# A change to a kernel

A Trainium2 kernel in raw Bass. Each change is traced through the code before it is run; then its result is given, and at the end why.

## The inputs

From the reference program:

~~~python
kernel_name = 'mk_cond_seq_d2_seqx_r4_4bc551'
~~~

The reference program's inputs, by name, type and shape:

~~~text
x: float32 [2, 1024, 288]
cond_1152: float32 [2, 288]
L0_cond_W_qkv: float32 [288, 864]
L0_cond_b_qkv: float32 [864]
L0_cond_W_proj: float32 [288, 288]
L0_cond_b_proj: float32 [288]
L0_cond_W_fc1: float32 [288, 1152]
L0_cond_b_fc1: float32 [1152]
L0_cond_W_fc2: float32 [1152, 288]
L0_cond_b_fc2: float32 [288]
L0_cond_W_ada: float32 [288, 1728]
L0_cond_b_ada: float32 [1728]
L1_cond_qkv_w: float32 [288, 864]
L1_cond_qkv_b: float32 [864]
L1_cond_proj_w: float32 [288, 288]
L1_cond_proj_b: float32 [288]
L1_cond_fc1_w: float32 [288, 1152]
L1_cond_fc1_b: float32 [1152]
L1_cond_fc2_w: float32 [1152, 288]
L1_cond_fc2_b: float32 [288]
L1_cond_ada_w: float32 [288, 1728]
L1_cond_ada_b: float32 [1728]
~~~

## The kernel

This version passes the check below. Parts that the changes do not touch are left out, as marked.

~~~python
from contextlib import ExitStack
import concourse.bass as bass
from concourse import mybir
F32 = mybir.dt.float32
F16 = mybir.dt.float16
BF16 = mybir.dt.bfloat16
ALU = mybir.AluOpType
ACT = mybir.ActivationFunctionType
AX = mybir.AxisListType
P = 128
B, L, C = 2, 1024, 288
H, D = 16, 18
FF = 4 * C
NT = B * L // P
TB = L // P
KB = 2
R = C - KB * P
EPS = 1e-6
HS, WS = 16.0, 64.0
UN = 1.0 / (HS * WS)
HG = 4
NG = B * H // HG
PARTS = 6
MR = 96
MROWS = 3 * HG
SK = PARTS * D + MROWS
KT = L // P
QC = 2
FT = FF // P
VW = 32
NW_QKV, NW_FC1, NW_FC2 = 3 * C, FF, C
def hidden_blocks_kernel(nc, x, cond, qkv_w, qkv_b, proj_w, proj_b, fc1_w, fc1_b, fc2_w, fc2_b,
                         ada_w, ada_b, identity, ones_rows, lo_rows, max_rows, zeros, out):
    gelus = [ACT.Gelu_apprx_tanh, ACT.Gelu]
    with ExitStack() as ctx:
        def sb(name, shape, dt=F32):
            return ctx.enter_context(nc.sbuf_tensor(name, shape, dt))
        def sem(name):
            return ctx.enter_context(nc.semaphore(name))
        x_sb = sb("x_sb", [P, NT, C])
        qk_sb = sb("qk_sb", [P, NT, 2 * C])
        v_sb = sb("v_sb", [P, NT, H, D + 1])
        stacks = sb("stacks", [P, 2, 2, HG, L], BF16)
        stage = sb("stage", [P, 2, TB, HG, SK], BF16)
        resid = sb("resid", [P, TB, HG * D])
        v_group = sb("v_group", [P, 2, KT, HG, VW])
        probs = sb("probs", [P, 2, HG, 512])
        w_qkv = sb("w_qkv", [P, 5, NW_QKV], F16)
# ... lines 49 to 51 left out
        w_raw = sb("w_raw", [P, FF])
        w_mask = sb("w_mask", [P, FF], F16)
        ada = sb("ada", [P, B, 6, C])
        o_cols = sb("o_cols", [P, QC, 512])
        fc2_bias = sb("fc2_bias", [P, C])
        ident = sb("ident", [P, P])
# ... lines 58 to 62 left out
        lo_row = sb("lo_row", [P, 1])
# ... lines 64 to 83 left out
        hT = [free[:, 6 * C + 320 * i:6 * C + 320 * (i + 1)].bitcast(F16).rearrange("p (k n) -> p k n", k=5)
# ... lines 85 to 89 left out
        free2 = stacks[:].rearrange("p a m h n -> p (a m h n)")
        h2T = free2[:, 0:2560].bitcast(F16).rearrange("p (k n) -> p k n", k=5)
        gs = free2[:, 2560:2560 + 2 * FT * 512].bitcast(F16).rearrange("p (f s n) -> p f s n", f=FT, s=2)
        g_sb = [free2[:, 11776 + 1024 * i:11776 + 1024 * (i + 1)].bitcast(F32) for i in range(2)]
        free3 = qk_sb[:].rearrange("p t n -> p (t n)")
        ada_w_sb = free3[0:96, 0:3 * 6 * C].rearrange("p (k n) -> p k n", k=3)
        ada_b_sb = free3[:, 3 * 6 * C:4 * 6 * C]
# ... lines 97 to 116 stand in the diff
                                                      sem("rstd_ready"))
        xn_done = [sem(f"xn_done{i}") for i in range(3)]
        xs_done = [sem(f"xs_done{i}") for i in range(3)]
        h_ready = [sem(f"h_ready{i}") for i in range(3)]
        hi_ready = [sem(f"hi_ready{i}") for i in range(3)]
        lo_ready = [sem(f"lo_ready{i}") for i in range(3)]
        turned = [sem(f"turned{i}") for i in range(3)]
        hT_ready = [sem(f"hT_ready{i}") for i in range(3)]
        qkv_mm, qk_ready, v_ready = sem("qkv_mm"), sem("qk_ready"), sem("v_ready")
        part_step, vg_ready = sem("part_step"), sem("vg_ready")
        stack_turned, stack_ready = sem("stack_turned"), sem("stack_ready")
        max_mm, max_done, neg_done, split_done = (sem("max_mm"), sem("max_done"), sem("neg_done"),
                                                  sem("split_done"))
        parts_ready, max_turned, max_row = sem("parts_ready"), sem("max_turned"), sem("max_row")
        scores_ready, probs_ready, pv_done = sem("scores_ready"), sem("probs_ready"), sem("pv_done")
        o_copied, o_turned, recip_done, o_ready = (sem("o_copied"), sem("o_turned"), sem("recip_done"),
                                                   sem("o_ready"))
        proj_mm, proj_y, x_mid = sem("proj_mm"), sem("proj_y"), sem("x_mid")
        fc1_mm, g_ready, g_hi, g_split = sem("fc1_mm"), sem("g_ready"), sem("g_hi"), sem("g_split")
        fc2_mm, fc2_y, fc2_g, x_new = sem("fc2_mm"), sem("fc2_y"), sem("fc2_g"), sem("x_new")
        out_done = sem("out_done")
        N_CONST = 8
        CONSTS = 16 * 4
        FULL, MIXED = 1, 6
        def weight_jobs(l):
            jobs = []
            for w, b, dst, n, done in ((qkv_w[l], qkv_b[l], w_qkv, NW_QKV, (qkv_mm, NT * l)),
# ... lines 144 to 147 left out
                src = [(slice(R * i, R * i + R), w[KB * P:C, :]) for i in range(3)]
                src += [(slice(3 * R + i, 3 * R + i + 1), b.rearrange("(a n) -> a n", a=1)) for i in range(2)]
                src += [(slice(3 * R + 2, P), zeros[0:R - 2, 0:n])]
                jobs.append((src, n, dst[:, 4, :], None, done))
            fc2_v = fc2_w[l].rearrange("(f p) n -> p f n", p=P)
            for f0, f1 in ((0, 4), (4, 8), (8, 9)):
                n = (f1 - f0) * C
                jobs.append(([(slice(0, P), fc2_v[:, f0:f1, :])], n,
                             w_fc2[:, 0, f0:f1, :].rearrange("p f n -> p (f n)"),
                             w_fc2[:, 1, f0:f1, :].rearrange("p f n -> p (f n)"), (fc2_mm, NT * l)))
            return jobs
# ... lines 159 to 164 stand in the diff
                if i == TB and j < 2:
                    side += [("T", 0, j + 2), ("T", 1, j + 2)]
                side.append(("S", j, i // 2, i % 2))
        SLOTS = 2 * KT
# ... lines 169 to 181 left out
        def _(sp):
            sp.dma_start(ident[:], identity).then_inc(const_in, 16)
            sp.dma_start(ones_raw[:], ones_rows).then_inc(const_in, 16)
            sp.dma_start(max_raw[:], max_rows).then_inc(const_in, 16)
            sp.dma_start(lo_row[:], lo_rows).then_inc(const_in, 16)
# ... lines 187 to 199 left out
            def load_weights(l, lo, hi):
                for i in range(lo, hi):
                    if NJ * l + i:
                        sp.wait_ge(w_ready, NJ * l + i)
                    for rows, src in JOBS[l][i][0]:
                        n = JOBS[l][i][1]
                        dst = w_raw[rows, 0:n]
                        if len(src.shape) == 3:
                            dst = dst.rearrange("p (f n) -> p f n", n=C)
                        sp.dma_start(dst, src).then_inc(w_in, 16)
# ... lines 210 to 221 left out
            for b in range(B):
                for t in range(TB):
                    sp.wait_ge(head_o, TB * b + t + 1)
                    sp.dma_start(turned_out[b, :, t * P:(t + 1) * P, :].rearrange("h p d -> p h d"),
                                 v_sb[:, TB * b + t, :, 0:D]).then_inc(o_stored, 16)
                sp.wait_ge(o_stored, 16 * TB * (b + 1))
                rows = turned_out[b].rearrange("h (a r) d -> (h a) (r d)", r=H).rearrange(
                    "(t p) (h d) -> p t h d", p=P, h=H)
                for t in range(TB):
                    sp.dma_start(v_sb[:, TB * b + t, :, 0:D], rows[:, t]).then_inc(o_loaded, 16)
            o_v = out.rearrange("b (t p) n -> p (b t) n", p=P)
            for c in range(4):
                sp.wait_ge(x_new, NT + 4 * c + 4)
                sp.dma_start(o_v[:, 4 * c:4 * c + 4, :], x_sb[:, 4 * c:4 * c + 4, :]).then_inc(out_done, 16)
            sp.wait_ge(out_done, 64)
# ... lines 237 to 243 stand in the diff
                pool.wait_ge(w_step, steps[0])
# ... lines 245 to 252 stand in the diff
                    chain(nc.gpsimd.tensor_copy(dst_hi, w_raw[:, 0:n]))
                    if dst_lo is None:
                        chain(nc.gpsimd.tensor_scalar(w_mask[:, 0:n], dst_hi, lo_row[:, 0:1], None, ALU.mult))
                        last = nc.gpsimd.tensor_tensor(dst_hi, w_raw[:, 0:n], w_mask[:, 0:n], ALU.subtract)
# ... lines 257 to 262 stand in the diff
                                        power[:], ALU.pow).then_inc(rstd_ready, 1)
            def cut_parts(src, m, order, n):
                st = stage[:, m].rearrange("p t h s -> p (t h) s")
                src4 = src.rearrange("p t (h d) -> p t h d", d=D)
                rs = resid[:].rearrange("p t (h d) -> p (t h) d", d=D)
                rs4 = resid[:].rearrange("p t (h d) -> p t h d", d=D)
                z4 = zero_col[:].unsqueeze(1).unsqueeze(1).to_broadcast([P, TB, HG, D])
                z3 = zero_col[:].unsqueeze(1).to_broadcast([P, TB * HG, D])
# ... lines 271 to 275 left out
                nc.gpsimd.tensor_tensor(rs4, src4, z4, ALU.add).then_inc(part_step, 1)
                pool.wait_ge(part_step, PSTEPS * n + 1)
                nc.gpsimd.tensor_tensor(at(first[0]), rs, z3, ALU.add).then_inc(part_step, 1)
                pool.wait_ge(part_step, PSTEPS * n + 2)
                nc.gpsimd.tensor_tensor(rs, rs, at(first[0]), ALU.subtract).then_inc(part_step, 1)
                pool.wait_ge(part_step, PSTEPS * n + 3)
                nc.gpsimd.tensor_tensor(at(first[1]), rs, z3, ALU.add).then_inc(part_step, 1)
                pool.wait_ge(part_step, PSTEPS * n + 4)
                last = nc.gpsimd.tensor_tensor(at(first[2]), rs, at(first[1]), ALU.subtract)
                for part in range(PARTS):
# ... lines 286 to 289 left out
                    for lo, hi in pieces:
                        zeros_in = zero_col[:].unsqueeze(1).to_broadcast([P, TB * HG, hi - lo])
                        last = nc.gpsimd.tensor_tensor(at(part, lo, hi), at(f, lo, hi), zeros_in, ALU.add)
                last.then_inc(part_step, 1)
            def group_parts(l, p, u, first_round):
                n = NG * l + 2 * p + u
                if first_round:
                    pool.wait_ge(qk_ready, NT * l + TB * (u + 1))
# ... lines 298 to 304 left out
                if first_round:
                    pool.wait_ge(v_ready, NT * l + TB * (u + 1))
                else:
                    pool.wait_ge(pv_done, SLOTS * (n - 1))
                nc.gpsimd.tensor_tensor(v_group[:, u, :, :, 0:D + 1],
                                        v_sb[:, TB * u:TB * (u + 1), bass.ds(p * HG, HG), :],
                                        zero_col[:].unsqueeze(1).unsqueeze(1).to_broadcast([P, TB, HG, D + 1]),
                                        ALU.add).then_inc(vg_ready, 1)
            chain(nc.gpsimd.memset(power[:], -0.5))
            chain(nc.gpsimd.memset(zero_col[:], 0.0))
# ... lines 315 to 321 stand in the diff
                        group_parts(l, 0, u, True)
                    with pool.Fori(1, HG) as p:
                        for u in range(2):
# ... lines 325 to 331 stand in the diff
                    nc.gpsimd.tensor_tensor(x_sb[:, t, :], x_sb[:, t, :], y_sb[:, t % 2, :],
                                            ALU.add).then_inc(x_mid, 1)
                add_projection(0)
                with pool.Fori(1, NT) as t:
# ... lines 336 to 340 left out
                def add_mlp(t):
                    n = NT * l + t
                    pool.wait_ge(fc2_y, n + 1)
                    nc.gpsimd.tensor_tensor(y_sb[:, t % 2, :], y_sb[:, t % 2, :], ada[:, t // TB, 5, :],
                                            ALU.mult).then_inc(fc2_g, 1)
                    pool.wait_ge(fc2_g, n + 1)
                    nc.gpsimd.tensor_tensor(x_sb[:, t, :], x_sb[:, t, :], y_sb[:, t % 2, :],
                                            ALU.add).then_inc(x_new, 1)
# ... lines 349 to 356 left out
        def _(dve):
            dve.wait_ge(const_in, CONSTS)
# ... lines 359 to 378 left out
            def normalise(ph, t, u, n, k, b, s):
                dve.wait_ge(rstd_ready, k + 1)
                nc.vector.tensor_scalar(xn[u], x_sb[:, t, :], mean_var[:, t, 0:1], rstd[:, bass.ds(t, 1)],
                                        ALU.subtract, ALU.mult).then_inc(xn_done[ph], 1)
                dve.wait_ge(xn_done[ph], n + 1)
                nc.vector.tensor_tensor(xn[u], xn[u], ada[:, b, s + 1, :], ALU.mult).then_inc(xs_done[ph], 1)
                dve.wait_ge(xs_done[ph], n + 1)
                nc.vector.tensor_tensor(hn[u], xn[u], ada[:, b, s, :], ALU.add).then_inc(h_ready[ph], 1)
            def low_part(ph, i, n):
                dve.wait_ge(hi_ready[ph], n + 1)
                nc.vector.tensor_tensor(hs4[i][:, 1, :], hn[i % 2], hs4[i][:, 0, :], ALU.subtract
                                        ).then_inc(lo_ready[ph], 1)
            def conditioning(l):
# ... lines 392 to 397 left out
                for i in range(4 * B):
# ... lines 399 to 401 left out
                    nc.vector.tensor_tensor(ada[:, b].rearrange("p s n -> p (s n)")[:, cols],
                                            bank(6 + i % 2)[:, 0:6 * C // 4], ada_b_sb[:, cols], ALU.add
                                            ).then_inc(ada_sum, 1)
                dve.wait_ge(ada_sum, 4 * B * (l + 1))
                shift, scale = ada[:, :, 0:4:3, :], ada[:, :, 1:5:3, :]
                nc.vector.tensor_scalar(shift, shift, HS, None, ALU.mult)
                nc.vector.tensor_scalar(scale, scale, 1.0, HS, ALU.add, ALU.mult).then_inc(ada_ready, 1)
# ... lines 409 to 415 stand in the diff
                if not peeled:
                    take_v(l, t - 2, u)
                low_part(0, u, NT * l + t)
            def reduce_scores(g, k, bk):
                j, i = divmod(k, 2 * TB)
                dve.wait_ge(max_mm, NS_STEPS * g + k + 1)
                nc.vector.reduce_max(row_max[:, j, i // 2, i % 2:i % 2 + 1], bank(bk), AX.X
                                     ).then_inc(max_done, 1)
            def split_maxima(g):
# ... lines 425 to 433 left out
                nc.vector.tensor_tensor(rest, neg, at[:, :, :, 0], ALU.subtract).then_inc(split_done, 1)
# ... lines 435 to 444 left out
            def normalise_o(g, p, u, c, bk):
                o = bank(bk).rearrange("p (k d) -> p k d", d=VW)
                dve.wait_ge(o_turned, QC * g + c + 1)
                nc.vector.reciprocal(o_recip[:, c].unsqueeze(2), o[:, :, D:D + 1]).then_inc(recip_done, 1)
# ... lines 449 to 466 left out
            def attention_half(l, p, u, bk, with_side):
                g, done = NG * l + 2 * p + u, 0
                for n in range(SLOTS):
# ... lines 470 to 472 left out
                    if with_side:
                        bk, done = side_slot(g + 1, 1 - u, n, bk, done)
                normalise_o(g, p, u, 1, bk % 2)
                return bk + 1
            def attention(l):
                bk, done = 0, 0
                for n in range(SLOTS):
                    bk, done = side_slot(NG * l, 0, n, bk, done)
# ... lines 481 to 492 left out
            def proj_low(l, t, u):
                dve.wait_ge(hi_ready[1], NT * l + t + 1)
                nc.vector.scalar_tensor_tensor(hs[u][:, 1, :].rearrange("p (h d) -> p h d", d=D),
                                               v_sb[:, t, :, 0:D], HS,
                                               hs[u][:, 0, :].rearrange("p (h d) -> p h d", d=D),
                                               ALU.mult, ALU.subtract).then_inc(lo_ready[1], 1)
# ... lines 499 to 503 left out
            def mlp_chunk(l, c, last):
                for f in range(FT):
                    n = FT * (4 * l + c) + f
                    dve.wait_ge(g_ready, n + 1)
                    nc.vector.tensor_scalar(gs[:, f, 0, :], g_sb[f % 2], HS, None, ALU.mult).then_inc(g_hi, 1)
# ... lines 509 to 515 left out
                    nc.vector.scalar_tensor_tensor(gs[:, f, 1, :], g_sb[f % 2], HS, gs[:, f, 0, :],
                                                   ALU.mult, ALU.subtract).then_inc(g_split, 1)
                for i in range(4 + 2):
                    if i < 4:
                        n = NT * l + 4 * c + i
                        dve.wait_ge(fc2_mm, n + 1)
                        if i > 1 or l or not isinstance(c, int) or c:
                            dve.wait_ge(x_new, n - 1)
                        nc.vector.scalar_tensor_tensor(y_sb[:, i % 2, :], bank(4 + i % 2)[:, 0:C], UN,
                                                       fc2_bias[:], ALU.mult, ALU.add).then_inc(fc2_y, 1)
                    if i > 1 and l == 0:
# ... lines 527 to 579 stand in the diff
                    if t >= 2:
                        take_projection(l, t - 2, t % 2, True)
                    if t >= 3:
                        mid_statistics(l, t - 3)
                with dve.Fori(2, TB) as i:
# ... lines 585 to 593 left out
                for i in range(4):
                    mlp_normalise(l, i, i)
                    low_part(2, i, NT * l + i)
                mlp_chunk(l, 0, False)
                with dve.Fori(1, 3) as c:
                    mlp_chunk(l, c, False)
                mlp_chunk(l, 3, True)
        @block.scalar
# ... lines 602 to 607 stand in the diff
                    act.wait_ge(turned[ph], n + 1 - gap)
                nc.scalar.activation(hs4[i][:, 0, :], hn[i % 2], ACT.Copy).then_inc(hi_ready[ph], 1)
            def take_hT(ph, u, n, dst):
                act.wait_ge(turned[ph], n + 1)
                nc.scalar.activation(dst, bank16(u, F16)[:, 0:5 * P].rearrange("p (k n) -> p k n", k=5),
# ... lines 613 to 620 stand in the diff
                if not peeled:
                    take_qk(l, t - 2, u)
                take_hT(0, u, NT * l + t, hT[u])
            def take_stack(g, par, step, k, bk):
                act.wait_ge(stack_turned, NT_STEPS * g + k + 1)
                nc.scalar.activation(stacks[0:SK, par, step[1], step[2], :], bank16(bk, BF16)[0:SK, :],
                                     ACT.Copy).then_inc(stack_ready, 1)
            def side_slot(g, par, n, bk, k):
                for step in sum(slot_side(n), []):
# ... lines 630 to 634 left out
            def exponents(g, n, first):
# ... lines 636 to 638 left out
                for pair in range(2):
                    act.wait_ge(scores_ready, 2 * s + pair + 1)
                    nc.scalar.activation(
                        probs[:, n % 2, 2 * pair:2 * pair + 2, :].rearrange("p h n -> p (h n)"),
                        ps[:, 2 + 2 * pair:4 + 2 * pair, :].rearrange("p b n -> p (b n)"),
                        ACT.Exp).then_inc(probs_ready, 1)
            def copy_o(g, c, first):
# ... lines 646 to 648 left out
                nc.scalar.activation(o_cols[:, c, :], bank(6 + c), ACT.Copy).then_inc(o_copied, 1)
# ... lines 650 to 672 left out
            def proj_tile(l, t, u, first):
# ... lines 674 to 676 left out
                nc.scalar.activation(hs[u][:, 0, :].rearrange("p (h d) -> p h d", d=D), v_sb[:, t, :, 0:D],
                                     ACT.Copy, scale=HS).then_inc(hi_ready[1], 1)
                take_hT(1, u, n, hT[u])
            def mlp_chunk(l, c, last):
                t1 = 4 * (c + 1)
                for f in range(FT):
                    n = FT * (4 * l + c) + f
                    act.wait_ge(fc1_mm, n + 1)
                    if l or not isinstance(c, int) or c or f > 1:
                        act.wait_ge(g_split, n if f == 0 else n - 1)
                    nc.scalar.activation(g_sb[f % 2], bank(2 + f % 2), gelus[l], scale=UN).then_inc(g_ready, 1)
                    if not last and f < 8 and f % 2 == 0:
                        high_part(2, f // 2, NT * l + t1 + f // 2, 4)
                if not last:
# ... lines 691 to 711 stand in the diff
                with act.Fori(1, TB) as i:
                    for u in range(2):
                        proj_tile(l, 2 * i + u, u, False)
                for i in range(4):
                    high_part(2, i, NT * l + i, 4 if l else 0)
                    take_hT(2, i % 2, NT * l + i, h2T[:, :, P * i:P * (i + 1)])
# ... lines 718 to 722 left out
        def _(pe):
            def turn(ph, u, n, first, parts=None):
                pe.wait_ge(lo_ready[ph], n + 1)
                if not first:
                    pe.wait_ge(hT_ready[ph], n - 1)
                at = bank16(u, F16)
                both = parts or hs[u]
                for s in range(2):
                    for k in range(KB):
                        blk = KB * s + k
                        nc.tensor.transpose(at[:, blk * P:(blk + 1) * P], both[:, s, k * P:(k + 1) * P], ident16[:])
                for i, part in enumerate((both[:, 0, KB * P:C], both[:, 1, KB * P:C], both[:, 0, KB * P:C],
                                          ones_blk[:])):
                    mm = nc.tensor.transpose(at[R * i:R * (i + 1), 4 * P:5 * P], part, ident16[:])
                mm.then_inc(turned[ph], 1)
            PRODUCTS = [(0, 0), (2, 0), (0, 2), (1, 1), (3, 1), (1, 3), (4, 4)]
            def qkv_mms(l, t, u, first):
                n = NT * l + t
                pe.wait_ge(hT_ready[0], n + 1)
                if not first:
# ... lines 743 to 753 stand in the diff
                if step[0] == "T":
                    _, m, j = step
                    k = count["T"]
                    if k == 0:
                        pe.wait_ge(part_step, 2 * PSTEPS * (g + 1))
                    for t in range(TB):
                        mm = nc.tensor.transpose(bank16(bk, BF16)[0:SK, t * P:(t + 1) * P],
                                                 stage[:, m, t, j, :], identb[:])
                    mm.then_inc(stack_turned, 1)
                    count["T"] += 1
                    return stack_ready, NT_STEPS * g + k + 1
                if step[0] == "S":
                    _, j, t, half = step
# ... lines 767 to 775 left out
                for t in range(TB):
                    mm = nc.tensor.transpose(bank16(bk, BF16)[MR:MR + MROWS, t * P:(t + 1) * P],
                                             max_parts[:, t, :], identb[:])
                mm.then_inc(max_turned, 1)
                return max_row, HG * (g + 1)
            def scores(g, u, n, pair, first):
# ... lines 782 to 787 left out
                for j in (2 * pair, 2 * pair + 1):
                    mm = nc.tensor.matmul(bank(2 + j), stacks[0:SK, u, 0, j, kt * P:(kt + 1) * P],
                                          stacks[0:SK, u, 1, j, c * 512:(c + 1) * 512], start=True, stop=True)
                mm.then_inc(scores_ready, 1)
            def weigh(g, u, n, first):
# ... lines 793 to 798 left out
                for j in range(HG):
                    mm = nc.tensor.matmul(bank(6 + c)[VW * j:VW * (j + 1), :], v_group[:, u, kt, j, :],
                                          probs[:, n % 2, j, :], start=(kt == 0), stop=(kt == KT - 1))
                mm.then_inc(pv_done, 1)
            def turn_o(g, c, bk, freed):
# ... lines 804 to 806 left out
                for q in range(TB // QC):
                    mm = nc.tensor.transpose(bank(bk)[:, q * P:(q + 1) * P], o_cols[:, c, q * P:(q + 1) * P],
# ... lines 809 to 811 left out
            def attention_half(l, p, u, bk, recent, with_side, last, first):
                g, count = NG * l + 2 * p + u, {"T": 0, "S": 0}
# ... lines 814 to 838 left out
            def attention(l):
                g0, bk, count = NG * l, 0, {"T": 0, "S": 0}
                recent = [(hT_ready[0], NT * (l + 1) - 1), (hT_ready[0], NT * (l + 1))]
                for n in range(SLOTS):
                    for step in sum(slot_side(n), []):
                        recent.append(side_step(g0, 0, step, count, bk % 2, recent.pop(0)))
                        bk += 1
                pe.wait_ge(qk_ready, NT * (l + 1))
                pe.wait_ge(v_ready, NT * (l + 1))
                scores(g0, 0, 0, 0, True)
                scores(g0, 0, 0, 1, True)
                def at_start(p):
                    g = g0 + 2 * p
                    return [(max_row, HG * (g + 1)), (o_ready, QC * g)]
# ... lines 853 to 855 left out
                with pe.Fori(1, HG - 1) as p:
# ... lines 857 to 862 left out
            def proj_mms(l, t, u, first):
# ... lines 864 to 867 left out
                for i, (a, w) in enumerate(PRODUCTS):
                    mm = nc.tensor.matmul(bank(2 + u)[:, 0:C], hT[u][:, a, :], w_proj[:, w, :],
                                          start=(i == 0), stop=(i == len(PRODUCTS) - 1))
                mm.then_inc(proj_mm, 1)
            def mlp_chunk(l, c, last):
                pe.wait_ge(hT_ready[2], NT * l + 4 * (c + 1))
                for f in range(FT):
# ... lines 875 to 877 left out
                    for i, (a, w) in enumerate(PRODUCTS):
                        mm = nc.tensor.matmul(bank(2 + f % 2), w_fc1[:, w, f * P:(f + 1) * P], h2T[:, a, :],
# ... lines 880 to 885 left out
                for i in range(4):
# ... lines 887 to 889 left out
                    for f in range(FT):
                        for a, w in ((0, 0), (1, 0), (0, 1)):
                            mm = nc.tensor.matmul(bank(4 + i % 2)[:, 0:C], gs[:, f, a, i * P:(i + 1) * P],
                                                  w_fc2[:, w, f, :], start=(f == 0 and (a, w) == (0, 0)),
                                                  stop=(f == FT - 1 and (a, w) == (0, 1)))
                    mm.then_inc(fc2_mm, 1)
            def conditioning(l):
                pe.wait_ge(cond_ready, l + 1)
                pe.wait_ge(ada_in, 32 * (l + 1))
                for i in range(4 * B):
# ... lines 900 to 902 left out
                    for k in range(3):
                        mm = nc.tensor.matmul(bank(6 + i % 2)[:, 0:6 * C // 4], cond_bc[:, k * B + b, :],
                                              ada_w_sb[:, k, q * 6 * C // 4:(q + 1) * 6 * C // 4],
                                              start=(k == 0), stop=(k == 2))
                    mm.then_inc(ada_mm, 1)
            pe.wait_ge(const_ready, 1)
            for l in range(2):
# ... lines 910 to 930 stand in the diff
                for t in range(2):
                    proj_mms(l, t, t, True)
                    turn(1, t, NT * l + t + 2, False)
                with pe.Fori(2, TB) as i:
                    for u in range(2):
                        proj_mms(l, 2 * i + u - 2, u, False)
                        turn(1, u, NT * l + 2 * i + u, False)
# ... lines 938 to 942 left out
                pe.wait_ge(w_ready, NJ * (l + 1))
# ... lines 944 to 981 left out
~~~

## The check

Each version is built for the chip and then run in the instruction-level simulator with its race detector on. The run must end, and the outputs must be finite and agree with the reference within bounds. A version can fail by a data race, a semaphore race, a deadlock, NaN or inf, wrong values, a read of memory that it has not written, or a refusal by the build. The simulator fills memory that was never written with NaN and refuses most reads of bytes that still belong to an earlier tile.

## Change 1, to the kernel above

~~~diff
--- before.py
+++ after.py
@@ -97,20 +97,30 @@
         ps = ctx.enter_context(nc.psum_tensor("ps", [P, 8, 512], F32))
         def bank(i):
             return ps[:, i, :]
+        HALF = 3 * C // 2
         def bank16(i, dt):
             return ps[:, i, :].bitcast(dt)
-        prod = free2[:, 0:2 * H * H * D].bitcast(F32)
-        head_s = free2[:, 2 * H * H * D:2 * H * H * D + 2 * H * H].bitcast(F32).rearrange("p (h k) -> p h k", h=H)
-        head_e = free2[:, 10240:10240 + 2 * H * H].bitcast(F32).rearrange("p (h k) -> p h k", h=H)
-        head_1 = free2[:, 11264:11264 + 2 * H].bitcast(F32)
-        head_2 = free2[:, 11392:11392 + 2 * H].bitcast(F32)
-        head_out = free2[:, 11520:11520 + 2 * C].bitcast(F32).rearrange("p (h d) -> p h d", h=H)
+        free4 = stage[:].rearrange("p m t h s -> p (m t h s)").bitcast(F32)
+        free5 = v_group[:].rearrange("p u k h d -> p (u k h d)")
+        qk_prod = free2[:, 0:2 * D * H * H].bitcast(F32)
+        qk_pair = free2[:, 2 * D * H * H:3 * D * H * H].bitcast(F32)
+        ev_low = free4[:, 0:H // 2 * C]
+        ev_high = [free4[:, H // 2 * C:H // 2 * C + H // 4 * C],
+                   free5[:, 0:H // 4 * C]]
+        head_s = free5[:, H // 4 * C:H // 4 * C + H * H].rearrange("p (h k) -> p h k", h=H)
+        head_e = [o_cols[:, i, 0:H * H].rearrange("p (h k) -> p h k", h=H) for i in range(2)]
+        head_max = o_cols[:, 0, H * H:H * H + H]
+        head_sum = o_cols[:, 0, H * H + H:H * H + 2 * H]
+        head_rec = [o_cols[:, 1, H * H + H * i:H * H + H * (i + 1)] for i in range(2)]
         turned_out = nc.dram_tensor("turned_out", (B, H, L, D), F32, kind="Internal").ap()
-        head_step, head_sub, head_exp, head_o = sem("head_step"), sem("head_sub"), sem("head_exp"), sem("head_o")
+        qk_mult, qk_paired, qk_summed = sem("qk_mult"), sem("qk_paired"), sem("qk_summed")
+        head_top, head_sub, head_exp = sem("head_top"), sem("head_sub"), sem("head_exp")
+        head_total, head_inv = sem("head_total"), sem("head_inv")
+        ev_mult, ev_paired, ev_summed, head_o = sem("ev_mult"), sem("ev_paired"), sem("ev_summed"), sem("head_o")
         o_stored, o_loaded = sem("o_stored"), sem("o_loaded")
         const_in, const_ready = sem("const_in"), sem("const_ready")
         x_in, ada_in, fc2_bias_in = sem("x_in"), sem("ada_in"), sem("fc2_bias_in")
-        w_in, w_ready, w_step = sem("w_in"), sem("w_ready"), sem("w_step")
+        w_in, w_ready, w_step, w_scaled = sem("w_in"), sem("w_ready"), sem("w_step"), sem("w_scaled")
         silu_ready, cond_ready = sem("silu_ready"), sem("cond_ready")
         ada_mm, ada_sum, ada_ready = sem("ada_mm"), sem("ada_sum"), sem("ada_ready")
         stat_raw, stat_agg, stat_ready, rstd_ready = (sem("stat_raw"), sem("stat_agg"), sem("stat_ready"),
@@ -159,6 +169,16 @@
         JOBS = [weight_jobs(l) for l in range(2)]
         NJ = len(JOBS[0])
         QKV_JOBS, PROJ_JOBS, FC1_JOBS = 3, 6, 9
+        ACT_JOBS = [(0, i) for i in range(QKV_JOBS)] + [(1, i) for i in range(QKV_JOBS, NJ)]
+        LAG = 6
+        FIRST, LAST = 8, NT
+        PEELED = [n for n in range(NT + LAG + 1) if n < FIRST or n >= LAST]
+        JOB_AT = {PEELED[i + 1]: QKV_JOBS + i for i in range(NJ - QKV_JOBS)}
+        def loaded(l, i):
+            jobs = (JOBS[0] + JOBS[1])[0:NJ * l + i + 1]
+            return 16 * sum(len(job[0]) for job in jobs)
+        def scaled(l, i):
+            return sum(2 + (JOBS[a][b][3] is None) for a, b in ACT_JOBS[0:ACT_JOBS.index((l, i)) + 1])
         side = [("T", 0, 0), ("T", 1, 0), ("T", 0, 1), ("T", 1, 1)]
         for j in range(HG):
             for i in range(2 * TB):
@@ -237,7 +257,6 @@
         @block.gpsimd
         def _(pool):
             steps = [0]
-            loaded = [0]
             def chain(ins):
                 steps[0] += 1
                 ins.then_inc(w_step, 1)
@@ -245,8 +264,7 @@
             def split_weights(l, first, end):
                 for i in range(first, end):
                     src, n, dst_hi, dst_lo, (done, count) = JOBS[l][i]
-                    loaded[0] += 16 * len(src)
-                    pool.wait_ge(w_in, loaded[0])
+                    pool.wait_ge(w_in, loaded(l, i))
                     if l:
                         pool.wait_ge(done, count)
                     chain(nc.gpsimd.tensor_scalar(w_raw[:, 0:n], w_raw[:, 0:n], WS, None, ALU.mult))
@@ -257,6 +275,29 @@
                     else:
                         last = nc.gpsimd.tensor_tensor(dst_lo, w_raw[:, 0:n], dst_hi, ALU.subtract)
                     last.then_inc(w_ready, 1)
+            def finish_weights(l, i):
+                _, n, dst_hi, dst_lo, _ = JOBS[l][i]
+                pool.wait_ge(w_scaled, scaled(l, i))
+                if dst_lo is None:
+                    last = nc.gpsimd.tensor_tensor(dst_hi, w_raw[:, 0:n], w_mask[:, 0:n], ALU.subtract)
+                else:
+                    last = nc.gpsimd.tensor_tensor(dst_lo, w_raw[:, 0:n], dst_hi, ALU.subtract)
+                last.then_inc(w_ready, 1)
+            def head_step(s):
+                if not isinstance(s, int) or 0 <= s - 6 < NT:
+                    t = s - 6
+                    pool.wait_ge(ev_mult, t + 1)
+                    for i in range(2):
+                        low = ev_low[:, H // 4 * C * i:H // 4 * C * (i + 1)]
+                        nc.gpsimd.tensor_tensor(low, low, ev_high[i], ALU.add).then_inc(ev_paired, 1)
+                if not isinstance(s, int) or 0 <= s - 3 < NT:
+                    t = s - 3
+                    if not isinstance(s, int) or t > 0:
+                        pool.wait_ge(qk_summed, t)
+                    pool.wait_ge(qk_mult, t + 1)
+                    half = D // 2 * H * H
+                    nc.gpsimd.tensor_tensor(qk_pair, qk_prod[:, 0:half], qk_prod[:, half:2 * half], ALU.add
+                                            ).then_inc(qk_paired, 1)
             def invert(t, n):
                 pool.wait_ge(stat_ready, n + 1)
                 nc.gpsimd.tensor_tensor(rstd[:, bass.ds(t, 1)], mean_var[:, t, 1:2],
@@ -315,7 +356,8 @@
             pool.wait_ge(const_in, CONSTS)
             with pool.Fori(0, NT) as t:
                 invert(t, t)
-            split_weights(0, 0, QKV_JOBS)
+            for i in range(QKV_JOBS):
+                finish_weights(0, i)
             for l in range(2):
                 if l == 0:
                     for u in range(2):
@@ -325,7 +367,15 @@
                             group_parts(l, p, u, False)
                     split_weights(0, QKV_JOBS, NJ)
                 else:
-                    split_weights(1, QKV_JOBS, NJ)
+                    for s in range(NT + LAG + 1):
+                        if s == FIRST:
+                            with pool.Fori(FIRST, LAST) as n:
+                                head_step(n)
+                        if s not in PEELED:
+                            continue
+                        head_step(s)
+                        if s in JOB_AT:
+                            finish_weights(1, JOB_AT[s])
                 stats = 2 * NT * l + NT
                 def add_projection(t):
                     pool.wait_ge(proj_y, NT * l + t + 1)
@@ -409,7 +459,7 @@
                 dve.wait_ge(ada_ready, l + 1)
             def take_v(l, t, u):
                 dve.wait_ge(qkv_mm, NT * l + t + 1)
-                nc.vector.tensor_scalar(v_sb[:, t, :, 0:D], bank(4 + 3 * u)[:, 0:C].rearrange(
+                nc.vector.tensor_scalar(v_sb[:, t, :, 0:D], bank(3 + 2 * u)[:, C // 2:HALF].rearrange(
                     "p (h d) -> p h d", d=D), UN, None, ALU.mult).then_inc(v_ready, 1)
             def qkv_tile(l, t, u, peeled):
                 normalise(0, t, u, NT * l + t, 2 * NT * l + t, t // TB, 0)
@@ -527,53 +577,88 @@
                         t = 4 * c + i - 2
                         dve.wait_ge(x_new, NT * l + t + 1)
                         statistics(t, 2 * NT * (l + 1) + t)
-            def attend_heads(t):
-                q = qk_sb[:, t, 0:C].rearrange("p (h d) -> p h d", d=D)
-                k = qk_sb[:, t, C:2 * C].rearrange("p (k d) -> p k d", d=D)
-                def then(ins, i):
-                    ins.then_inc(head_step, 1)
-                    dve.wait_ge(head_step, 7 * t + i)
+            def multiply_qk(t):
+                q = qk_sb[:, t, 0:C].rearrange("p (h d) -> p d h", d=D)
+                k = qk_sb[:, t, C:2 * C].rearrange("p (k d) -> p d k", d=D)
+                if not isinstance(t, int) or t:
+                    dve.wait_ge(qk_paired, t)
                 dve.wait_ge(qk_ready, NT + t + 1)
-                qb = q.unsqueeze(2).to_broadcast([P, H, H, D])
-                kb = k.unsqueeze(1).to_broadcast([P, H, H, D])
-                then(nc.vector.tensor_tensor(prod.rearrange("p (h k d) -> p h k d", h=H, k=H), qb, kb, ALU.mult), 1)
-                then(nc.vector.tensor_reduce(head_s, prod.rearrange("p (h k d) -> p h k d", h=H, k=H),
-                                             AX.X, ALU.add), 2)
-                then(nc.vector.tensor_reduce(head_1, head_s, AX.X, ALU.max), 3)
-                nc.vector.tensor_tensor(head_s, head_s, head_1.unsqueeze(2).to_broadcast([P, H, H]),
+                nc.vector.tensor_tensor(qk_prod.rearrange("p (d h k) -> p d h k", d=D, h=H),
+                                        q.unsqueeze(3).to_broadcast([P, D, H, H]),
+                                        k.unsqueeze(2).to_broadcast([P, D, H, H]), ALU.mult).then_inc(qk_mult, 1)
+            def subtract_maxima(t):
+                sums = bank(6)[:, 0:H * H].rearrange("p (h k) -> p h k", h=H)
+                dve.wait_ge(qk_summed, t + 1)
+                nc.vector.tensor_reduce(head_max, sums, AX.X, ALU.max).then_inc(head_top, 1)
+                if not isinstance(t, int) or t:
+                    dve.wait_ge(head_exp, t)
+                dve.wait_ge(head_top, t + 1)
+                nc.vector.tensor_tensor(head_s, sums, head_max.unsqueeze(2).to_broadcast([P, H, H]),
                                         ALU.subtract).then_inc(head_sub, 1)
+            def weigh_v(t, u):
+                e = head_e[u].rearrange("p h k -> p k h")
                 dve.wait_ge(head_exp, t + 1)
-                then(nc.vector.tensor_reduce(head_2, head_e, AX.X, ALU.add), 4)
-                then(nc.vector.reciprocal(head_1, head_2), 5)
-                eb = head_e.unsqueeze(2).to_broadcast([P, H, D, H])
-                for h0 in range(0, H, 4):
-                    vb = v_sb[:, t, :, 0:D].rearrange("p k d -> p d k").unsqueeze(1).to_broadcast([P, 4, D, H])
-                    last = nc.vector.tensor_tensor(
-                        prod[:, h0 * D * H:(h0 + 4) * D * H].rearrange("p (h d k) -> p h d k", h=4, d=D),
-                        eb[:, h0:h0 + 4], vb, ALU.mult)
-                then(last, 6)
-                then(nc.vector.tensor_reduce(head_out,
-                                             prod.rearrange("p (h d k) -> p h d k", h=H, d=D),
-                                             AX.X, ALU.add), 7)
-                nc.vector.tensor_tensor(v_sb[:, t, :, 0:D], head_out, head_1.unsqueeze(2).to_broadcast([P, H, D]),
-                                        ALU.mult).then_inc(head_o, 1)
+                nc.vector.tensor_reduce(head_sum, head_e[u], AX.X, ALU.add).then_inc(head_total, 1)
+                def part(dst, k0, k1):
+                    n = k1 - k0
+                    return nc.vector.tensor_tensor(
+                        dst.rearrange("p (k h d) -> p k h d", k=n, h=H),
+                        e[:, k0:k1].unsqueeze(3).to_broadcast([P, n, H, D]),
+                        v_sb[:, t, k0:k1, 0:D].unsqueeze(2).to_broadcast([P, n, H, D]), ALU.mult)
+                if not isinstance(t, int) or t:
+                    dve.wait_ge(ev_paired, 2 * t)
+                part(ev_high[0], H // 2, 3 * H // 4)
+                part(ev_high[1], 3 * H // 4, H)
+                dve.wait_ge(head_total, t + 1)
+                nc.vector.reciprocal(head_rec[u], head_sum).then_inc(head_inv, 1)
+                if not isinstance(t, int) or t:
+                    dve.wait_ge(ev_summed, t)
+                part(ev_low, 0, H // 2).then_inc(ev_mult, 1)
+            def normalise_heads(t, u):
+                dve.wait_ge(head_inv, t + 1)
+                dve.wait_ge(ev_summed, t + 1)
+                nc.vector.tensor_tensor(v_sb[:, t, :, 0:D], bank(7)[:, 0:C].rearrange("p (h d) -> p h d", d=D),
+                                        head_rec[u].unsqueeze(2).to_broadcast([P, H, D]), ALU.mult
+                                        ).then_inc(head_o, 1)
+            def head_step(s, u):
+                def inside(lag):
+                    return not isinstance(s, int) or 0 <= s - lag < NT
+                if inside(0):
+                    normalise(0, s, u, NT + s, 2 * NT + s, s // TB, 0)
+                if inside(3):
+                    multiply_qk(s - 3)
+                if inside(2):
+                    take_v(1, s - 2, u)
+                if inside(0):
+                    low_part(0, u, NT + s)
+                if inside(4):
+                    subtract_maxima(s - 4)
+                if inside(5):
+                    weigh_v(s - 5, 1 - u)
+                if inside(6):
+                    normalise_heads(s - 6, u)
             dve.wait_ge(x_in, 16 * 6)
             with dve.Fori(0, NT) as t:
                 statistics(t, t)
             for l in range(2):
                 conditioning(l)
-                for t in range(2):
-                    qkv_tile(l, t, t, True)
-                with dve.Fori(1, TB) as i:
+                if l == 0:
+                    for t in range(2):
+                        qkv_tile(l, t, t, True)
+                    with dve.Fori(1, TB) as i:
+                        for u in range(2):
+                            qkv_tile(l, 2 * i + u, u, False)
                     for u in range(2):
-                        qkv_tile(l, 2 * i + u, u, False)
-                for u in range(2):
-                    take_v(l, NT - 2 + u, u)
-                if l == 0:
+                        take_v(l, NT - 2 + u, u)
                     attention(l)
                 else:
-                    with dve.Fori(0, NT) as t:
-                        attend_heads(t)
+                    for s in range(FIRST):
+                        head_step(s, s % 2)
+                    with dve.Fori(FIRST // 2, LAST // 2) as i:
+                        for u in range(2):
+                            head_step(2 * i + u, u)
+                    for s in range(LAST, NT + LAG + 1):
+                        head_step(s, s % 2)
                     dve.wait_ge(o_loaded, 16 * NT)
                 for t in range(4):
                     proj_low(l, t, t % 2)
@@ -602,6 +687,39 @@
         def _(act):
             act.wait_ge(x_in, 16 * 6)
             nc.scalar.activation(silu_t[:], cond_t[:], ACT.Silu).then_inc(silu_ready, 1)
+            steps = [0]
+            def scale_weights(l, i):
+                src, n, dst_hi, dst_lo, (done, count) = JOBS[l][i]
+                def chain(ins):
+                    steps[0] += 1
+                    ins.then_inc(w_scaled, 1)
+                    act.wait_ge(w_scaled, steps[0])
+                act.wait_ge(w_in, loaded(l, i))
+                if l:
+                    act.wait_ge(done, count)
+                chain(nc.scalar.activation(w_raw[:, 0:n], w_raw[:, 0:n], ACT.Copy, scale=WS))
+                chain(nc.scalar.activation(dst_hi, w_raw[:, 0:n], ACT.Copy))
+                if dst_lo is None:
+                    chain(nc.scalar.activation(w_mask[:, 0:n], dst_hi, ACT.Copy, scale=lo_row[:, 0:1]))
+            def head_step(s, u):
+                def inside(lag):
+                    return not isinstance(s, int) or 0 <= s - lag < NT
+                if inside(0):
+                    high_part(0, u, NT + s, 2)
+                if inside(2):
+                    take_qk(1, s - 2, u)
+                if inside(0):
+                    take_hT(0, u, NT + s, hT[u])
+                if inside(4):
+                    t = s - 4
+                    if not isinstance(s, int) or t > 1:
+                        act.wait_ge(ev_mult, t - 1)
+                    act.wait_ge(head_sub, t + 1)
+                    nc.scalar.activation(head_e[u].rearrange("p h k -> p (h k)"),
+                                         head_s.rearrange("p h k -> p (h k)"), ACT.Exp).then_inc(head_exp, 1)
+            act.wait_ge(const_in, CONSTS)
+            for i in range(QKV_JOBS):
+                scale_weights(0, i)
             def high_part(ph, i, n, gap):
                 act.wait_ge(h_ready[ph], n + 1)
                 if gap:
@@ -613,8 +731,10 @@
                                      ACT.Copy).then_inc(hT_ready[ph], 1)
             def take_qk(l, t, u):
                 act.wait_ge(qkv_mm, NT * l + t + 1)
-                nc.scalar.activation(qk_sb[:, t, 0:C], bank(2 + 3 * u)[:, 0:C], ACT.Copy, scale=UN * D ** -0.5)
-                nc.scalar.activation(qk_sb[:, t, C:2 * C], bank(3 + 3 * u)[:, 0:C], ACT.Copy, scale=UN
+                nc.scalar.activation(qk_sb[:, t, 0:C], bank(2 + 2 * u)[:, 0:C], ACT.Copy, scale=UN * D ** -0.5)
+                k = ps[:, 2 + 2 * u:4 + 2 * u, :].rearrange("p b n -> p (b n)")[:, C:C + 2 * (512 - C)]
+                nc.scalar.activation(qk_sb[:, t, C:2 * C].rearrange("p (x n) -> p x n", x=2),
+                                     k.rearrange("p (x n) -> p x n", x=2)[:, :, 0:C // 2], ACT.Copy, scale=UN
                                      ).then_inc(qk_ready, 1)
             def qkv_tile(l, t, u, peeled):
                 high_part(0, u, NT * l + t, 0 if peeled and l == 0 else 2)
@@ -691,21 +811,27 @@
                     for i in range(4):
                         take_hT(2, i % 2, NT * l + t1 + i, h2T[:, :, P * i:P * (i + 1)])
             for l in range(2):
-                for t in range(2):
-                    qkv_tile(l, t, t, True)
-                with act.Fori(1, TB) as i:
+                if l == 0:
+                    for t in range(2):
+                        qkv_tile(l, t, t, True)
+                    with act.Fori(1, TB) as i:
+                        for u in range(2):
+                            qkv_tile(l, 2 * i + u, u, False)
                     for u in range(2):
-                        qkv_tile(l, 2 * i + u, u, False)
-                for u in range(2):
-                    take_qk(l, NT - 2 + u, u)
-                if l == 0:
+                        take_qk(l, NT - 2 + u, u)
                     attention(l)
                     act.wait_ge(o_ready, QC * NG)
                 else:
-                    with act.Fori(0, NT) as t:
-                        act.wait_ge(head_sub, t + 1)
-                        nc.scalar.activation(head_e.rearrange("p h k -> p (h k)"),
-                                             head_s.rearrange("p h k -> p (h k)"), ACT.Exp).then_inc(head_exp, 1)
+                    for s in range(NT + LAG + 1):
+                        if s == FIRST:
+                            with act.Fori(FIRST // 2, LAST // 2) as i:
+                                for u in range(2):
+                                    head_step(2 * i + u, u)
+                        if s not in PEELED:
+                            continue
+                        head_step(s, s % 2)
+                        if s in JOB_AT:
+                            scale_weights(1, JOB_AT[s])
                     act.wait_ge(o_loaded, 16 * NT)
                 for t in range(2):
                     proj_tile(l, t, t, l == 0)
@@ -743,11 +869,37 @@
                     pe.wait_ge(qk_ready, n - 1)
                     pe.wait_ge(v_ready, n - 1)
                 for i, (a, w) in enumerate(PRODUCTS):
-                    for o in range(3):
-                        mm = nc.tensor.matmul(bank(2 + 3 * u + o)[:, 0:C], hT[u][:, a, :],
-                                              w_qkv[:, w, o * C:(o + 1) * C],
+                    for o in range(2):
+                        mm = nc.tensor.matmul(bank(2 + 2 * u + o)[:, 0:HALF], hT[u][:, a, :],
+                                              w_qkv[:, w, o * HALF:(o + 1) * HALF],
                                               start=(i == 0), stop=(i == len(PRODUCTS) - 1))
                 mm.then_inc(qkv_mm, 1)
+            def head_step(s, u):
+                def inside(lag):
+                    return not isinstance(s, int) or 0 <= s - lag < NT
+                if inside(2):
+                    qkv_mms(1, s - 2, u, isinstance(s, int) and s - 2 < 2)
+                if inside(6):
+                    t = s - 6
+                    if not isinstance(s, int) or t:
+                        pe.wait_ge(head_o, t)
+                    for k in range(H // 2):
+                        if k % (H // 4) == 0:
+                            pe.wait_ge(ev_paired, 2 * t + 1 + k // (H // 4))
+                        mm = nc.tensor.matmul(bank(7)[:, 0:C], ident[:], ev_low[:, k * C:(k + 1) * C],
+                                              start=(k == 0), stop=(k == H // 2 - 1))
+                    mm.then_inc(ev_summed, 1)
+                if inside(0):
+                    turn(0, u, NT + s, isinstance(s, int) and s < 2)
+                if inside(3):
+                    t = s - 3
+                    if not isinstance(s, int) or t:
+                        pe.wait_ge(head_sub, t)
+                    pe.wait_ge(qk_paired, t + 1)
+                    for d in range(D // 2):
+                        mm = nc.tensor.matmul(bank(6)[:, 0:H * H], ident[:], qk_pair[:, d * H * H:(d + 1) * H * H],
+                                              start=(d == 0), stop=(d == D // 2 - 1))
+                    mm.then_inc(qk_summed, 1)
             def side_step(g, par, step, count, bk, freed):
                 sem_freed, value = freed
                 pe.wait_ge(sem_freed, value)
@@ -910,21 +1062,30 @@
                 conditioning(l)
                 if l:
                     pe.wait_ge(fc2_y, NT * l)
-                turn(0, 0, NT * l, True)
-                turn(0, 1, NT * l + 1, True)
-                pe.wait_ge(w_ready, NJ * l + QKV_JOBS)
-                qkv_mms(l, 0, 0, True)
-                turn(0, 0, NT * l + 2, False)
-                qkv_mms(l, 1, 1, True)
-                turn(0, 1, NT * l + 3, False)
-                with pe.Fori(2, TB) as i:
+                if l == 0:
+                    turn(0, 0, 0, True)
+                    turn(0, 1, 1, True)
+                    pe.wait_ge(w_ready, QKV_JOBS)
+                    qkv_mms(l, 0, 0, True)
+                    turn(0, 0, 2, False)
+                    qkv_mms(l, 1, 1, True)
+                    turn(0, 1, 3, False)
+                    with pe.Fori(2, TB) as i:
+                        for u in range(2):
+                            qkv_mms(l, 2 * i + u - 2, u, False)
+                            turn(0, u, 2 * i + u, False)
                     for u in range(2):
-                        qkv_mms(l, 2 * i + u - 2, u, False)
-                        turn(0, u, NT * l + 2 * i + u, False)
-                for u in range(2):
-                    qkv_mms(l, NT - 2 + u, u, False)
-                if l == 0:
+                        qkv_mms(l, NT - 2 + u, u, False)
                     attention(l)
+                else:
+                    pe.wait_ge(w_ready, NJ + QKV_JOBS)
+                    for s in range(FIRST):
+                        head_step(s, s % 2)
+                    with pe.Fori(FIRST // 2, LAST // 2) as i:
+                        for u in range(2):
+                            head_step(2 * i + u, u)
+                    for s in range(LAST, NT + LAG + 1):
+                        head_step(s, s % 2)
                 pe.wait_ge(w_ready, NJ * l + PROJ_JOBS)
                 for t in range(2):
                     turn(1, t, NT * l + t, True)
~~~

### Trace

1. Hunks in order.
 - Views: stage becomes `free4` (`ev_low`, `ev_high[0]`), v_group becomes `free5` (`ev_high[1]`, `head_s`), o_cols holds `head_e`, `head_max`, `head_sum`, `head_rec`, and stacks holds `qk_prod`, `qk_pair`. New semaphores are added.
 - Tables: `ACT_JOBS`, `PEELED`, `JOB_AT`, `loaded`, `scaled`.
 - Pool: `finish_weights`, `head_step`; qkv weights of layer 0 and late weights of layer 1 are split between ACT and Pool.
 - DVE: `take_v` reads bank 3+2u; head attention becomes a seven-stage pipeline.
 - ACT: `scale_weights`, `head_step`, new `take_qk`.
 - PE: qkv in two 432-column matmuls per product; sums in banks 6 and 7; layer 1 pipelined.

2. Do the views fit? SK = 120, so stage is 2·8·4·120 = 7680 bf16 = 3840 fp32. `ev_low` takes 2304 and `ev_high[0]` ends at 3456. v_group has 2048: 1152, then `head_s` to 1408. An o_cols column has 512: `head_e` 256, then `head_max` and `head_sum` to 288; `head_rec` to 288 in the other. Stacks has 16384 bf16: `qk_prod` to 9216, `qk_pair` to 13824. All fit.

3. Does `free` (which holds hT) share stage or v_group? Its definition is left out. In layer 0, however, `group_parts` fills stage after `qk_ready` 8 and v_group after `v_ready` 8, while qkv of later tiles still uses hT, so those buffers were already disjoint from it. The old MLP contents of stacks are read by PE and DVE before `fc2_y`, and DVE writes `qk_prod` after that.

4. Columns. q is columns 0..287 of bank 2+2u. k is 288..431 there and 0..143 of the next bank. The flattened slice 288:736 in two pieces of 224, first 144 each, gives exactly 288.. and 512... v is 144:432 of bank 3+2u. 432 fp32 fit one bank. u=0 uses banks 2,3 and u=1 uses 4,5, so 6 and 7 are free for the sums.

5. Bank 3+2u now has two readers: ACT's k half and DVE's `take_v`, both behind `wait_ge(qkv_mm, NT * l + t + 1)`. Is there an order? At s, DVE's `multiply_qk(s-3)` waits for `qk_ready` of tile s-3, not s-2, so nothing orders the two reads of tile s-2. Formerly v had its own bank, 4+3u. The Trainium skill's PSUM page says two engines on one bank and quadrant collide, reads against reads included. The columns are disjoint and neither writes. Whether the simulator's detector flags two reads is not shown, so this remains the open risk.

6. PE overwriting these banks: `qkv_mms` waits `qk_ready` and `v_ready` at n-1, i.e. tile t-2, the same parity. For t=0,1 in layer 1, `pe.wait_ge(fc2_y, NT * l)` stands ahead. Ordered.

7. Job tables. NJ = 12. PEELED is 0..7 and 16..22; JOB_AT maps 1..7 to jobs 3..9, then 16 to 10 and 17 to 11. ACT and Pool use the same table. `loaded` equals the former running total. SP loads job i only after `w_ready` NJ·l+i, so w_raw and w_mask cannot be overwritten before Pool's last read. `w_scaled` has increments from ACT alone, and ACT waits after each one. Overwriting layer 0's weights is guarded by `act.wait_ge(done, count)`. lo_row is covered by ACT's wait on const_in.

8. Can weights deadlock with the pipeline? At s=1 ACT waits for job 3's load, then Pool finishes it. SP's unseen load lines stand before the `head_o` loop, and after that loop only the output store follows, so SP reaches the loads without head_o. At s=4 ACT's exp needs `head_sub` 1, from DVE's s=4, which needs `qk_summed` 1 from PE's s=3, which needs Pool's pair at s=3, issued before Pool's finish of job 5. No cycle.

9. Trip s=6. Pool: `ev_mult` 1, two adds, `ev_paired` 2. PE: qkv tile 4, then eight matmuls behind `ev_paired` 1 and 2, `ev_summed` 1, then turn 6. DVE: normalise 6, multiply 3 (`qk_paired` 3 from Pool s=5), take_v 4, low_part 6, subtract 2 (`qk_summed` 3 from PE s=5), weigh_v 1 (`ev_paired` 2, `ev_summed` 1), normalise_heads 0. Every need is met by an earlier issue. s=7: PE waits `head_o` 1, just issued. s=8..15 repeat this in the loops; s=22 runs only lag 6, t=15.

10. Overwrites. `qk_prod`: `qk_paired` t. `qk_pair`: `qk_summed` t. `ev_high`: `ev_paired` 2t. `ev_low`: `ev_summed` t. `head_s`: `head_exp` t. `head_e[u]`: `ev_mult` t-1, so weigh_v(t-2) is past. Bank 6: `head_sub` t; bank 7: `head_o` t. Parities: exp of t=s-4 uses u, weigh_v of s-5 uses 1-u, normalise of s-6 uses u; each is t%2.

11. DVE reads after DVE writes: `head_max`, `head_sum` and `head_rec` have `head_top`, `head_total`, `head_inv`. Does v_sb from `take_v(t)` at s=t+2 reach weigh_v at t+5 ordered? `dve.wait_ge(head_top, t + 1)` at s=t+4 follows a later DVE instruction; that queue is strict FIFO, so the write is finished.

12. hT[u] of s is written after `turned`, and PE issues `qkv_mms(s-2)` before `turn(s)`; the skill's TensorE page has matmuls finish in program order. The old readers are done.

13. Arithmetic. d 0..8 plus d 9..17, then nine identity matmuls, sum all 18. k 0..3 gains 8..11, 4..7 gains 12..15, and eight matmuls sum sixteen heads. Division by `head_sum` comes last. Each instruction has at most one PSUM tensor input, and Pool touches only SBUF. Pointer `scale` on ACTIVATE is described by the skill.

14. Weighing: waits, bytes, banks and values close. The riskiest access is the simultaneous read of bank 3+2u by ACT and DVE; its columns are disjoint, nothing writes there, and `qk_ready` with `v_ready` holds the next write. The chip would treat it as a collision, and a detector that does so too would report a bank conflict first. Expected: a pass, with that conflict as the main way to fail.

Verdict before the run: it passes the check (chance of passing: 62 in 100).

### Result

The version failed with a data race.

~~~text
PsumBankConflict: PSUM bank conflict (core 0): Activation READ(ps) and the earlier DVE READ(ps) both use PSUM bank 3, partitions 0-31, and nothing orders them: the earlier instruction is DVE instruction #96 and engine Activation is only synchronized with DVE instructions through #95.
Prior Instruction I-980 : DVE TensorScalarPtr out=[dt.float32@v_sb_set:R[DVE_tmp_978][[4864, 128], [19, 16], [1, 18]]] in=[dt.float32@ps_set+1680:[[4096, 128], [1, 288]], 0.0009765625] op0=AluOpType.mult reverse0=False op1=AluOpType.bypass reverse1=False apply_transpose=False is_tensor_scalar_addr=False is_scalar_tensor_tensor=False is_tensor_tensor_scan=False negate_second_output=False  update:S[v_ready]++1
Current Instruction I-3688 : ACT Activation out=[dt.float32@qk_sb_set:R[Activation_tmp_3686][[9216, 128], [1, 288]]] in=[dt.float32@ps_set+1312:[[4096, 128], [224, 2], [1, 144]], 0, 0.0009765625, 0] func=ActivationFunctionType.Copy  update:S[qk_ready]++1
~~~

## Trying a fix

Step 5 found it: the DVE read at +1680 is `take_v` in bank 3, the Activation read at +1312 is the k half in `take_qk`, and nothing orders them. `take_v` must wait for that tile's `qk_ready`, which covers both parities, both layers and every caller.

~~~diff
--- before.py
+++ after.py
@@ -460,4 +460,5 @@
             def take_v(l, t, u):
                 dve.wait_ge(qkv_mm, NT * l + t + 1)
+                dve.wait_ge(qk_ready, NT * l + t + 1)
                 nc.vector.tensor_scalar(v_sb[:, t, :, 0:D], bank(3 + 2 * u)[:, C // 2:HALF].rearrange(
                     "p (h d) -> p h d", d=D), UN, None, ALU.mult).then_inc(v_ready, 1)
~~~

The second activation of `take_qk` increments `qk_ready`, so DVE enters the shared bank only after it. No cycle appears: at step s, before `take_qk(s - 2)`, ACT needs `normalise(s)`, issued before `take_v(s - 2)`, and otherwise results of earlier DVE steps; PE already waits for both counts before refilling. The remaining risk is a second fault in the new pipeline's drain or its weight split, which the early stop hid. A pass is more likely. Chance of passing: 75 in 100.

The patched version failed with a data race.

~~~text
RaceCondition: Single-core race (core 0)
WRITE(o_cols) without proper synchronization with prior op READ(o_cols) which is DVE instruction #1318, but this WRITE is only synchronized with DVE instructions through #1315.
Prior Instruction I-3087 : DVE Reciprocal wait:S[head_total]>=15 out=[dt.float32@o_cols_set+768:[[1024, 128], [1, 16]]] in=[dt.float32@o_cols_set+272:[[1024, 128], [1, 16]]]  update:S[head_inv]++1
Current Instruction I-3094 : DVE TensorReduce wait:S[head_exp]>=16 out=[dt.float32@o_cols_set+272:[[1024, 128], [1, 16]]] in=[dt.float32@o_cols_set+512:[[1024, 128], [16, 16], [1, 16]]] op=AluOpType.add axis=AxisListType.X  update:S[head_total]++1
~~~

### A second try, on top of the first

The first fault is gone: the bank conflict is not reported, and a fault that it hid now shows. In the message both instructions are DVE's. The earlier one, behind `head_total` 15, is `weigh_v(14)`'s reciprocal reading `head_sum` at +272; the later one, behind `head_exp` 16, is `weigh_v(15)`'s sum rewriting it. While `subtract_maxima` runs, its `head_top` wait in the same step covers that reciprocal. At s=20 lag 4 is outside, so that wait is missing. `head_exp` 16 reaches back only to `head_sub` 16, issued at s=19 before the reciprocal, and `normalise_heads(13)` waits for `head_inv` 14 alone. The change's single `head_sum` set this off. `weigh_v` must wait for `head_inv` t before the sum. `head_rec` needs nothing: `head_total` 16 follows its last reader.

~~~diff
--- before.py
+++ after.py
@@ -600,4 +600,6 @@
                 e = head_e[u].rearrange("p h k -> p k h")
                 dve.wait_ge(head_exp, t + 1)
+                if not isinstance(t, int) or t:
+                    dve.wait_ge(head_inv, t)
                 nc.vector.tensor_reduce(head_sum, head_e[u], AX.X, ALU.add).then_inc(head_total, 1)
                 def part(dst, k0, k1):
~~~

`head_inv` t is raised by the reciprocal of tile t-1, issued one step earlier on the same queue, so the wait always ends and orders the read before the sum. In the drain, `ev_paired` 30 and `ev_summed` 15 cover the other rewrites of `weigh_v(15)`, and `normalise_heads(15)` waits for `head_inv` and `ev_summed` 16. What remains is the layer 1 projection and MLP, which may not have been checked yet; a pass is likely. Chance of passing: 83 in 100.

The patched version passed the check.

The run bears out both waits, which cure the faults and leave the pipeline standing; the patched version was not run on a chip. Whether a chip would have met the second fault is not shown either: two DVE instructions, the `ev_low` product and `normalise_heads(13)`, stand between the reciprocal and the sum. The v read no longer overlaps the tile's q and k reads. "Must" is too strong twice: the second activation of `take_qk` could wait for `v_ready` instead, or `head_sum` have one buffer per parity, like `head_rec`. "`head_inv` 14 alone" is false: `normalise_heads(13)` also waits for `ev_summed` 14, likewise too early.

## Why change 1 failed

The Trainium skill's PSUM page decides the first fault: ScalarE and VectorE reads of one bank and quadrant collide when they overlap in time, even in disjoint columns, and on the chip mostly return wrong data. Before the change v had a bank of its own, `bank(4 + 3 * u)`.

The second message gives its rule: a DVE instruction that rewrites a buffer needs a wait or an explicit drain that covers its last reader, on the same queue too. The old code waited on `head_step` after its reciprocal.

The trace in hindsight. Step 5 found the pair and the missing order, and quoted the page's warning that reads collide too. It then left it open with "Whether the simulator's detector flags two reads is not shown", and step 14 set it aside because "nothing writes there". The page's rule covers reads against reads, so the missing order should have decided the forecast.

Step 14's remark that `qk_ready` with `v_ready` holds the next write orders PE against the readers and says nothing of ACT against DVE. Step 5 also argued only layer 1's pipeline; layer 0's `qkv_tile` has the same pair.

Step 10 omitted `head_sum`, and the second run failed on it, so step 14's "waits, bytes, banks and values close" is false of the waits. Step 9 stopped at the steady trips and got the drain wrong: "s=22 runs only lag 6, t=15" is false, for 22 - 6 is 16, outside the tiles; tile 15 is normalised at s=21. A walk through s=20, where `subtract_maxima` no longer runs, would have shown the missing wait that the patched version adds.

To carry over. When matmul outputs are repacked into fewer PSUM banks, list the readers and writers of each bank by engine: two engines in one bank and quadrant need an order by waits, direct or through a third engine, even if both only read disjoint columns. Then walk a pipeline's drain as well as its steady trips, for a stage that has stopped takes its waits with it.
